# A change to a kernel

A Trainium2 kernel in raw Bass. Each change is traced through the code before it is run; then its result is given, and at the end why.

## The inputs

The reference program's inputs, by name, type and shape:

~~~text
L0_attn_X: float32 [1, 1024, 256]
L0_attn_Wq: float32 [256, 256]
L0_attn_Wk: float32 [256, 64]
L0_attn_Wv: float32 [256, 64]
L0_attn_Wo: float32 [256, 256]
L0_ffn_gate_weight: float32 [16, 256]
L0_ffn_expert_bias: float32 [16]
L0_ffn_gate_proj: float32 [16, 128, 256]
L0_ffn_up_proj: float32 [16, 128, 256]
L0_ffn_down_proj: float32 [16, 256, 128]
L0_ffn_shared_gate: float32 [128, 256]
L0_ffn_shared_up: float32 [128, 256]
L0_ffn_shared_down: float32 [256, 128]
L0_c: float32 [1, 256]
L0_wmod: float32 [256, 1536]
L1_attn_Wq: bfloat16 [4, 256, 256]
L1_attn_bq: bfloat16 [4, 256]
L1_attn_Wk: bfloat16 [4, 256, 256]
L1_attn_bk: bfloat16 [4, 256]
L1_attn_Wv: bfloat16 [4, 256, 256]
L1_attn_bv: bfloat16 [4, 256]
L1_attn_Wo: bfloat16 [4, 256, 256]
L1_attn_bo: bfloat16 [4, 256]
L1_ffn_gate_w: float32 [64, 256]
L1_ffn_gate_bias: float32 [64]
L1_ffn_w1: float32 [64, 64, 256]
L1_ffn_w2: float32 [64, 256, 64]
L1_ffn_shared_up: float32 [256, 256]
L1_ffn_shared_down: float32 [256, 256]
L1_c: float32 [1, 256]
L1_wmod: float32 [256, 1536]
~~~

## The kernel

This version passes the check below. Parts that the changes do not touch are left out, as marked.

~~~python
import concourse.bass as bass
from concourse import mybir
from concourse.alu_op_type import AluOpType as ALU
from contextlib import ExitStack
import itertools
import numpy as np
F32 = mybir.dt.float32
F32R = mybir.dt.float32r
BF16 = mybir.dt.bfloat16
I32 = mybir.dt.int32
ACT = mybir.ActivationFunctionType
AX = mybir.AxisListType
P = 128
T = 1024
D = 256
NJ = T // P
NC = D // P
HALF = 512
NH = T // HALF
BANKS = 8
EPS = 1e-5
HEADS, KV_HEADS, DH = 32, 8, 8
GQ = HEADS // KV_HEADS
# ... lines 24 to 43 left out
class Chip:
    def __init__(self, nc, ctx):
        self.nc, self.ctx = nc, ctx
        self.ps = ctx.enter_context(nc.psum_tensor("ps", [P, BANKS, HALF], F32))
        self.xT = self.sb("xT", [P, NC, T])
        self.h_hi = self.sb("h_hi", [P, NC, T], F32R)
        self.h_lo = self.sb("h_lo", [P, NC, T], F32R)
        self.ident = self.sb("ident", [P, P])
        self.mods = [self.sb(f"mod{i}", [P, 12]) for i in range(2)]
        self.part_sems = [self.sem("ln_" + s) for s in
                          ("tok", "rstd", "xna", "xnd", "back", "hi", "hf", "lo", "ord")]
        self.parts, self.marks = 0, 0
        self.warm, self.warmed = self.sb("warm", [P, 16]), 0
    def sb(self, name, shape, dt=F32, ctx=None):
# ... lines 58 to 66 stand in the diff
def mod_col(chip, layer, which, c):
    return chip.mods[layer][:, which * NC + c:which * NC + c + 1]
class Modulation:
    loaded = False
    def __init__(self, nc, chip, ctx, layer, c_cols, wmod):
        n = f"mo{layer}_"
        self.nc, self.chip, self.mod, self.c_cols, self.wmod = nc, chip, chip.mods[layer], c_cols, wmod
        self.w = chip.sb(n + "w", [P, NC, 6 * D], ctx=ctx)
        self.c_in = chip.sb(n + "c", [P, NC], ctx=ctx)
        self.c_act = chip.sb(n + "ca", [P, NC], ctx=ctx)
        self.tmp = chip.sb(n + "t", [P, 3, 2, NC], ctx=ctx)
        self.raw = chip.sb(n + "raw", [P, 6 * NC], ctx=ctx)
        self.w_in, self.c_done, self.act_done, self.mm_done, self.kept, self.ready, self.order_sem = (
            chip.sem(n + s) for s in ("w_in", "c_in", "act", "mm", "kept", "ready", "ord"))
    def load(self, sp):
        sp.dma_start(self.c_in[:], self.c_cols).then_inc(self.c_done, 16)
        sp.dma_start(self.w[:], self.wmod.rearrange("(k p) n -> p k n", p=P)).then_inc(self.w_in, 16)
    def split(self, pool):
        pass
# ... lines 86 to 99 stand in the diff
    def columns(self, dve, source, done):
        nc, tmp = self.nc, self.tmp
        order = Order(dve, self.order_sem)
        dve.wait_ge(done, 1)
        order.link(nc.vector.tensor_copy(self.mod[:], source))
        by_kind = self.mod[:].rearrange("p (w c) -> p w c", c=NC)
        scales, gates = by_kind[:, 1::3, :], by_kind[:, 2::3, :]
        sign, size, minus = (tmp[:, i] for i in range(3))
        order.mark(nc.vector.tensor_scalar(scales, scales, 1.0, None, ALU.add))
        order.mark(nc.vector.tensor_scalar(sign, gates, 0.0, None, ALU.is_ge))
        order.link(nc.vector.tensor_scalar(minus, gates, -1.0, None, ALU.mult))
        order.mark(nc.vector.tensor_scalar(sign, sign, 2.0, -1.0, ALU.mult, ALU.add))
        order.link(nc.vector.tensor_tensor(size, gates, minus, ALU.max))
        order.link(nc.vector.tensor_scalar(size, size, 0.25, None, ALU.max))
        nc.vector.tensor_tensor(gates, sign, size, ALU.mult).then_inc(self.ready, 1)
        dve.wait_ge(self.ready, 1)
def first_load(nc, chip, x, ident, others, att):
    with ExitStack() as ctx:
        xt = chip.sb("x_tok", [P, NJ, D], ctx=ctx)
# ... lines 119 to 123 left out
        def _(sp):
            sp.dma_start(chip.ident[:], ident).then_inc(id_in, 16)
# ... lines 126 to 128 left out
            for weights in others:
                weights.load(sp)
        @block.tensor
        def _(pe):
            pe.wait_ge(id_in, 16)
            for half in range(NH):
                pe.wait_ge(x_in[half], 16)
                for c in range(NC):
                    for q in range(4):
                        last = nc.tensor.transpose(chip.ps[:, half * NC + c, q * P:(q + 1) * P],
                                                   xt[:, half * 4 + q, c * P:(c + 1) * P], chip.ident[:])
                    last.then_inc(turned, 1)
        @block.gpsimd
        def _(pool):
            att.clear_rest(pool)
        @block.vector
        def _(dve):
            att.clear_some(dve)
            for half in range(NH):
                for c in range(NC):
                    dve.wait_ge(turned, half * NC + c + 1)
                    nc.vector.tensor_copy(chip.xT[:, c, half * HALF:(half + 1) * HALF],
                                          chip.ps[:, half * NC + c, :])
class NormTiles:
    def __init__(self, chip, ctx, name, xn=None, hf=None, pair=None):
        n = f"ln{name}_"
        self.xn = chip.sb(n + "xn", [P, 4, D], ctx=ctx) if xn is None else xn
        self.hf = chip.sb(n + "hf", [P, NC, HALF], ctx=ctx) if hf is None else hf
# ... lines 157 to 170 left out
class NormPart:
    STATS, INVERT = 9, 2 + 3 * RSQRT_STEPS
    def __init__(self, nc, chip, tiles, layer, shift, scale, half, token_banks, back_banks, inverts=1):
        self.nc, self.chip, self.layer, self.shift, self.scale, self.half = nc, chip, layer, shift, scale, half
# ... lines 175 to 181 left out
        self.k = chip.parts
        chip.parts += 1
        (self.tok_ready, self.rstd_ready, self.xn_act, self.xn_dve, self.back_ready,
# ... lines 185 to 189 left out
    def tokens(self, j):
        return self.chip.ps[:, self.token_banks[j // 2], (j % 2) * D:(j % 2 + 1) * D]
    def columns(self):
        return slice(self.half * HALF, (self.half + 1) * HALF)
    def turn_in(self, pe):
        for j in range(4):
            for c in range(NC):
                last = self.nc.tensor.transpose(
                    self.chip.ps[:, self.token_banks[j // 2], (j % 2) * D + c * P:(j % 2) * D + (c + 1) * P],
                    self.chip.xT[:, c, self.half * HALF + j * P:self.half * HALF + (j + 1) * P], self.chip.ident[:])
            if j % 2:
                last.then_inc(self.tok_ready, 1)
    def turn_back(self, pe):
        pe.wait_ge(self.xn_act, 2 * self.k + 2)
        pe.wait_ge(self.xn_dve, 2 * self.k + 2)
        for c in range(NC):
            for j in range(4):
                last = self.nc.tensor.transpose(self.chip.ps[:, self.back_banks[c], j * P:(j + 1) * P],
                                                self.xn[:, j, c * P:(c + 1) * P], self.chip.ident[:])
# ... lines 209 to 220 left out
    def invert(self, dve):
# ... lines 222 to 232 left out
        nc.vector.scalar_tensor_tensor(nmr, self.all_mv[:, :, 0], -1.0, rstd, ALU.mult, ALU.mult)\
            .then_inc(self.rstd_ready, self.inverts)
# ... lines 235 to 238 left out
    def scale_act(self, act):
        act.wait_ge(self.rstd_ready, self.k + 1)
# ... lines 241 to 248 left out
        chip, nc = self.chip, self.nc
# ... lines 250 to 261 left out
        chip, nc = self.chip, self.nc
# ... lines 263 to 269 left out
        chip, nc = self.chip, self.nc
        for c in range(NC):
            if c:
                dve.wait_ge(self.hf_ready, self.k + 1)
            dve.wait_ge(self.hi_ready, 3 * self.k + 2 + c)
            nc.vector.tensor_tensor(chip.h_lo[:, c, self.columns()], self.hf[:, c, :],
                                    chip.h_hi[:, c, self.columns()].bitcast(F32), ALU.subtract)\
                .then_inc(self.lo_ready, 1)
    def done(self, eng):
        eng.wait_ge(self.lo_ready, NC * self.k + NC)
def first_norm(nc, chip, parts, beside, mod):
    block_of = nc.Block()
# ... lines 282 to 288 stand in the diff
                part.turn_in(pe)
            mod.products(pe, BANKS - 1)
            pe.wait_ge(mod.ready, 1)
            for part in parts:
                part.turn_back(pe)
            chip.keep_busy(0, 3)
        @block.vector
        def _(dve):
            for part in parts:
                part.stats(dve)
            parts[-1].invert(dve)
            for part in parts:
                part.scale_dve(dve)
            mod.columns(dve, chip.ps[:, BANKS - 1, 0:6 * NC], mod.mm_done)
            for part in parts:
                part.finish_scale(dve)
            for part in parts:
                part.finish_low(dve)
        @block.scalar
        def _(act):
            mod.activate(act)
            for part in parts:
                part.scale_act(act)
            act.wait_ge(mod.ready, 1)
            for part in parts:
# ... lines 314 to 322 left out
class Attention0Weights:
    loaded = True
    def __init__(self, nc, chip, ctx, wq, wk, wv, output, rep_q, rep_k, lanes):
        self.nc = nc
        self.sources = (wq, 0, D), (wk, D, D + 64), (wv, D + 64, D + 128)
        self.constants = rep_q, rep_k, lanes
        self.raw = chip.sb("ap_w", [P, NC, D + 2 * 64], ctx=ctx)
        self.wd = [chip.sb(f"ap_wd{i}", [P, NC, 5, 2, 64], F32R, ctx) for i in range(2)]
        self.wv = [chip.sb(f"ap_wv{i}", [P, NC, 64], F32R, ctx) for i in range(2)]
        self.rk = output.out[:, 0:4, :].rearrange("p j (g n) -> p (j g) n", n=P)
        self.rk_r = chip.sb("ap_rk_r", [P, KV_HEADS, P], F32R, ctx)
        self.rq = chip.sb("ap_rq", [P, 2, P], ctx=ctx)
        self.lane = chip.sb("ap_lane", [P, 2], ctx=ctx)
        self.w_in, self.c_in, self.w_split, self.r_ready, self.v_zeroed, self.order_sem = (
            chip.sem("ap_" + s) for s in ("w", "c", "split", "r", "vz", "sord"))
    def load(self, sp):
        rep_q, rep_k, lanes = self.constants
        for w, a, b in self.sources:
            sp.dma_start(self.raw[:, :, a:b], w.rearrange("(k p) n -> p k n", p=P)).then_inc(self.w_in, 16)
# ... lines 342 to 348 stand in the diff
                for k in range(NC)]
        v = self.raw[:, :, 5 * 64:6 * 64]
# ... lines 351 to 356 stand in the diff
        order.settle()
        nc.gpsimd.tensor_tensor(self.wv[1][:], v, self.wv[0][:].bitcast(F32), ALU.subtract)\
            .then_inc(self.w_split, 1)
        pool.wait_ge(self.c_in, 48)
        pool.wait_ge(self.w_split, 1)
        order.mark(nc.gpsimd.tensor_copy(self.rk_r[:], self.rk))
        order.mark(nc.gpsimd.tensor_copy(id_r[:], ident[:]))
        order.settle()
        nc.gpsimd.tensor_copy(repq_r[:], self.rq[:]).then_inc(self.r_ready, 1)
class Attention0:
    loaded = True
    KREPS = 4
    def __init__(self, nc, chip, ctx, wq, wk, wv, output, rep_q, rep_k, lanes):
        self.nc, self.chip, self.output = nc, chip, output
# ... lines 371 to 373 left out
        self.repq_r = chip.sb("a_repq_r", [P, 2, P], F32R, ctx)
        self.id_r = chip.sb("a_id_r", [P, P], F32R, ctx)
        self.kk = [chip.sb(f"a_kk{i}", [P, GQ, T], F32R, ctx) for i in range(2)]
        self.zeroed, self.kk_done = (chip.sem("a_" + s) for s in ("zeroed", "kk_done"))
        self.weights = Attention0Weights(nc, chip, ctx, wq, wk, wv, output, rep_q, rep_k, lanes)
    def clear_some(self, dve):
        self.nc.vector.memset(self.kk[0][:].bitcast(mybir.dt.uint32), 0).then_inc(self.zeroed, 1)
    def clear_rest(self, pool):
        self.nc.gpsimd.memset(self.vall[:], 0.0).then_inc(self.weights.v_zeroed, 1)
        self.nc.gpsimd.memset(self.kk[1][:].bitcast(mybir.dt.uint32), 0).then_inc(self.zeroed, 1)
        pool.wait_ge(self.weights.v_zeroed, 1)
        self.nc.gpsimd.memset(self.vall[:, :, :, DH:DH + 1], 1.0).then_inc(self.zeroed, 1)
# ... lines 386 to 394 stand in the diff
    LEAD = 10
    KREPS = att.KREPS
    REP_STEP = 1
    SLOTS, LAG = 4, 2
    SCALE = float(DH) ** -0.5
    BLOCKS, BLOCKS_Q = GQ * NJ, GQ * NH
    SCORE_BANKS, MAX_BANKS, MAX_SIZE, PVB = (0, 2), (4, 6), (2, 1), 7
    QA_STEP, QB_STEP, TURN_STEP = 3, 6, 4
    TURN_LAST, OUT_TURN, OUT_PRODUCTS = 3, 4, 6
    ao = att.output
    with ExitStack() as ctx:
        qT, krep, vall, repq_r, id_r, out, kk = att.qT, att.krep, att.vall, att.repq_r, att.id_r, att.output.out, att.kk
        weights = att.weights
        wd, wvp, rk_r, lane = weights.wd, weights.wv, weights.rk_r, weights.lane
        hi = chip.sb("ap_hi", [P, 2, HALF], F32R, ctx)
        qa = chip.sb("ac_qa", [P, 2, HALF], F32R, ctx)
        qb = chip.sb("ac_qb", [P, 2, HALF], F32R, ctx)
        probs = chip.sb("ac_p", [P, SLOTS, GQ, HALF], ctx=ctx)
        ot = chip.sb("ac_ot", [P, 2, HALF], ctx=ctx)
        part = chip.sb("ac_mxp", [P, 2, BLOCKS], ctx=ctx)
        nm = chip.sb("ac_nm", [P, 2, 4, GQ], ctx=ctx)
        m4 = chip.sb("ac_m4", [P, 2, 4, P], F32R, ctx)
        rinv = chip.sb("ac_ri", [P, 2, 4, GQ], ctx=ctx)
# ... lines 418 to 420 left out
        m4q = m4[:].rearrange("p u q (h r) -> p u q h r", h=GQ)
# ... lines 422 to 480 left out
        for u in range(UNITS):
            for kt in range(STEPS):
                if kt == TURN_STEP and u:
                    m_place["turn", u - 1] = len(m_place), 1
                step_blocks[u, kt] = m_until(BLOCKS + LEAD + GQ * (u * STEPS + kt + 1))
# ... lines 486 to 493 left out
        def _(pe):
# ... lines 495 to 506 left out
            def job(k):
                t, half = JOBS[k]
                cols = slice(half * HALF, (half + 1) * HALF)
# ... lines 510 to 513 left out
            def values_weights():
                bank = s_bank(("v", 0))
                for half in range(NH):
                    cols = slice(half * HALF, (half + 1) * HALF)
# ... lines 518 to 521 left out
            def values_turned():
                bank, width = s_bank(("v turned", 0)), KV_HEADS * DH
                pe.wait_ge(score_free, s_place["v", 0][0] + 1)
                for j in range(NJ):
                    last = nc.tensor.transpose(ps[:, bank, j * width:(j + 1) * width],
                                               vT[:, j // 4, (j % 4) * P:(j % 4 + 1) * P],
                                               chip.ident[0:width, 0:width])
                last.then_inc(score_full, 1)
            def keys(g):
                bank = s_bank(("rep", g))
                if g == 0:
                    pe.wait_ge(weights.r_ready, 1)
                    pe.wait_ge(job_done, NH)
                for half in range(NH):
                    last = nc.tensor.matmul(ps[:, bank + half, :], rk_r[:, g, :],
                                            qT[:, 4, half * HALF:(half + 1) * HALF], start=True, stop=True)
                last.then_inc(score_full, 1)
            def spread_q(u):
                g, qh = group_of(u)
                pe.wait_ge(job_done, NH + (g // 2) * NH + qh + 1)
                nc.tensor.matmul(ps[:, s_bank(("qa", u)), :], repq_r[:, g % 2, :],
                                 qT[:, g // 2, qh * HALF:(qh + 1) * HALF], start=True, stop=True)\
                    .then_inc(score_full, 1)
            def spread_q_max(u):
# ... lines 546 to 548 left out
                nc.tensor.matmul(ps[:, bank, :], repq_r[:, g % 2, :], qT[:, g // 2, qh * HALF:(qh + 1) * HALF],
                                 start=True, stop=False)
                for q in range(4):
                    last = nc.tensor.matmul(ps[:, bank, q * P:(q + 1) * P], m4[:, u % 2, q, :], id_r[:],
                                            start=False, stop=(q == 3))
                last.then_inc(score_full, 1)
            def max_blocks(x):
                bank = m_bank(x)
                for i in range(m_place[x][1]):
# ... lines 558 to 563 left out
                    if qh == 0 and j == 0 and half == 0:
                        pe.wait_ge(att.kk_done, g * GQ + 2 * pair + tile + 1)
                    last = nc.tensor.matmul(ps[:, bank + i, :], qa[rows, u % 2, j * P:(j + 1) * P],
                                            kk[g % 2][rows, h, half * HALF:(half + 1) * HALF], start=True, stop=True)
# ... lines 568 to 578 left out
            def values(step):
# ... lines 580 to 585 left out
                for h in range(GQ):
# ... lines 587 to 590 left out
            def turn(u):
                pe.wait_ge(o_out, u + 1)
                bank = m_bank(("turn", u))
                for q in range(4):
                    last = nc.tensor.transpose(ps[:, bank, q * P:(q + 1) * P], ot[:, u % 2, q * P:(q + 1) * P],
                                               chip.ident[:])
                last.then_inc(max_full, 1)
            pe.wait_ge(weights.w_split, 1)
# ... lines 599 to 616 left out
            for u in range(UNITS):
                for kt in range(STEPS):
# ... lines 619 to 638 left out
                    if u == UNITS - 1 and kt == OUT_TURN:
                        pe.wait_ge(max_free, m_place["turn", u - 1][0] + 1)
                        ao.turn(pe, 0, T_BANKS)
                    if u == UNITS - 1 and kt >= OUT_PRODUCTS:
                        ao.product(pe, 0, kt - OUT_PRODUCTS, M_BANKS)
                    values(u * STEPS + kt - LAG)
            ao.done(pe, 0)
# ... lines 646 to 650 left out
        def _(act):
# ... lines 652 to 666 left out
            def keep_keys(g):
                n, slot, _, _ = s_place["rep", g]
                act.wait_ge(score_full, n + 1)
                if g >= KREPS:
                    act.wait_ge(att.kk_done, (g - KREPS + 1) * GQ)
# ... lines 672 to 723 left out
        def _(dve):
            order = Order(dve, order_sem)
            def join(k):
                t, half = JOBS[k]
                dve.wait_ge(score_free, s_place["job", k][0] + 1)
                nc.vector.scalar_tensor_tensor(qT[:, t, half * HALF:(half + 1) * HALF],
# ... lines 730 to 755 left out
            def outputs(u):
# ... lines 757 to 759 left out
                turned = ps[:, MAX_BANKS[n % 2], :].rearrange("p (q h r) -> p q h r", q=4, h=GQ)
                order.link(nc.vector.reciprocal(rinv[:, u % 2], turned[:, :, :, DH]))
                cols = out[:, qh * 4:(qh + 1) * 4, g * (GQ * DH):(g + 1) * (GQ * DH)]
                nc.vector.tensor_tensor(cols.rearrange("p q (h d) -> p q h d", h=GQ), turned[:, :, :, 0:DH],
                                        rinv[:, u % 2].unsqueeze(3).to_broadcast([P, 4, GQ, DH]), ALU.mult)\
# ... lines 765 to 779 left out
            ao.keep_hi(dve, nc.vector.tensor_copy, 0, T_BANKS)
            ao.keep_lo(dve, 0, T_BANKS)
            ao.residual(dve, 0, M_BANKS)
            norm.stats(dve)
            outputs(UNITS - 1)
        @block.gpsimd
        def _(pool):
            pool.wait_ge(att.zeroed, 3)
            for g in range(KV_HEADS):
                pool.wait_ge(score_free, s_place["rep", g][0] + 1)
                if g >= 2:
                    pool.wait_ge(max_free, maxima_of((g - 1) * NH - 1))
                    pool.wait_ge(score_free, exps_done((g - 1) * NH - 1, STEPS - 1))
# ... lines 793 to 798 stand in the diff
        self.out = chip.sb("a_out", [P, NJ, D], ctx=ctx)
        self.w_hi, self.w_lo = (chip.sb("ao_w" + s, [P, NC, D], F32R, ctx)[:] for s in "hl")
        self.hf = chip.sb("ao_hf", [P, NC, HALF], ctx=ctx)
        self.w_raw = self.hf[:, 0, :].rearrange("p (k n) -> p k n", k=NC)
        self.w_in, self.w_split, self.turned, self.hi_done, self.lo_done, self.mm, self.added, self.order_sem = (
            chip.sem("ao_" + s) for s in ("wi", "ws", "turned", "hi", "lo", "mm", "add", "ord"))
    def load(self, sp):
        sp.dma_start(self.w_raw, self.wo.rearrange("(k p) n -> p k n", p=P)).then_inc(self.w_in, 16)
    def split(self, eng, ops):
        order = Order(eng, self.order_sem)
        eng.wait_ge(self.w_in, 16)
        order.link(ops.tensor_copy(self.w_hi, self.w_raw))
        ops.tensor_tensor(self.w_lo, self.w_raw, self.w_hi.bitcast(F32), ALU.subtract).then_inc(self.w_split, 1)
    def columns(self, half):
        return slice(half * HALF, (half + 1) * HALF)
    def turn(self, pe, half, banks):
        for c in range(NC):
            for q in range(4):
                last = self.nc.tensor.transpose(self.chip.ps[:, banks[c], q * P:(q + 1) * P],
                                                self.out[:, half * 4 + q, c * P:(c + 1) * P], self.chip.ident[:])
# ... lines 819 to 829 left out
    def product(self, pe, half, c, banks):
        cols = self.columns(half)
        pe.wait_ge(self.w_split, 1)
# ... lines 833 to 837 left out
    def residual(self, dve, half, banks):
        for c in range(NC):
            cols = self.columns(half)
            dve.wait_ge(self.mm, half * NC + c + 1)
            self.nc.vector.scalar_tensor_tensor(self.chip.xT[:, c, cols], self.chip.ps[:, banks[c], :],
                                                mod_col(self.chip, 0, 2, c), self.chip.xT[:, c, cols],
                                                ALU.mult, ALU.add).then_inc(self.added, 1)
    def done(self, eng, half):
        eng.wait_ge(self.added, (half + 1) * NC)
def attention0_output(nc, chip, ao, parts, beside, exp, T_BANKS, M_BANKS):
    with nc.Block() as block:
        @block.sync
        def _(sp):
            exp.load(sp)
            for weights in beside:
                weights.load(sp)
# ... lines 854 to 859 stand in the diff
        @block.tensor
        def _(pe):
# ... lines 862 to 870 stand in the diff
            parts[0].invert(dve)
            ao.residual(dve, 1, M_BANKS)
            parts[0].finish_scale(dve)
            parts[1].stats(dve)
            parts[0].finish_low(dve)
        @block.scalar
        def _(act):
            ao.keep_hi(act, lambda dst, src: nc.scalar.activation(dst, src, ACT.Copy), 1, T_BANKS)
            parts[0].scale_act(act)
            parts[0].scale_rest(act)
            parts[0].finish_act(act)
class Router:
    loaded = False
    BANK = 6
    def __init__(self, nc, chip, ctx, tag, gate_w, gate_b, tri, n_experts, n_groups, top_groups, top_k, scaling):
        self.nc, self.chip, self.sources, E, G = nc, chip, (gate_w, gate_b, tri), n_experts, n_groups
# ... lines 887 to 892 left out
        (self.w_in, self.b_in, self.w_split, self.split_order, self.logit_mm, self.sig_done, self.score_turned,
         self.bias_added, self.kept, self.cw_ready, self.turned, self.ready, self.order_sem) = (
# ... lines 895 to 897 left out
        chip, E, G = self.chip, self.E, self.G
# ... lines 899 to 915 left out
    def split(self, pool):
        order = Order(pool, self.split_order)
        pool.wait_ge(self.w_in, 16)
        order.link(self.nc.gpsimd.tensor_copy(self.hi[:], self.raw[:]))
        self.nc.gpsimd.tensor_tensor(self.lo[:], self.raw[:], self.hi[:].bitcast(F32), ALU.subtract)\
            .then_inc(self.w_split, 1)
    def logits(self, pe, half):
        chip, E = self.chip, self.E
        pe.wait_ge(self.w_split, 1)
        cols = slice(half * HALF, (half + 1) * HALF)
        three_parts(chip.ps[0:E, self.BANK + half, :], self.nc,
# ... lines 927 to 929 left out
    def turn_scores(self, pe):
        for j in range(NJ):
            if j % 4 == 0:
                pe.wait_ge(self.sig_done, j // 4 + 1)
            last = self.nc.tensor.transpose(self.chip.ps[:, self.BANK, j * self.E:(j + 1) * self.E],
                                            self.scoreT[:, j * P:(j + 1) * P], self.chip.ident[0:self.E, 0:self.E])
        last.then_inc(self.score_turned, 1)
    def turn(self, pe):
        pe.wait_ge(self.cw_ready, 1)
        for j in range(NJ):
            last = self.nc.tensor.transpose(self.chip.ps[0:self.E, self.BANK + j // 4, (j % 4) * P:(j % 4 + 1) * P],
                                            self.cw[:, j, :], self.chip.ident[:])
            if j % 4 == 3:
                last.then_inc(self.turned, 1)
    def scores(self, act, half):
        act.wait_ge(self.logit_mm, half + 1)
        self.nc.scalar.activation(self.scoreT[:, half * HALF:(half + 1) * HALF],
                                  self.chip.ps[0:self.E, self.BANK + half, :], ACT.Sigmoid)\
            .then_inc(self.sig_done, 1)
    def keep_scores(self, act):
        act.wait_ge(self.bias_added, 1)
        self.nc.scalar.activation(self.score[:],
                                  self.chip.ps[:, self.BANK, 0:NJ * self.E].rearrange("p (j e) -> p j e", j=NJ), ACT.Copy)\
            .then_inc(self.kept, 1)
    def choose(self, dve, between):
# ... lines 955 to 964 left out
        turned = self.chip.ps[:, self.BANK, 0:NJ * E].rearrange("p (j e) -> p j e", j=NJ)
# ... lines 966 to 1018 left out
        dve.wait_ge(self.kept, 1)
# ... lines 1020 to 1026 left out
    def keep(self, dve):
        for half in range(NH):
            dve.wait_ge(self.turned, half + 1)
            self.nc.vector.tensor_copy(self.cwT[:, half * HALF:(half + 1) * HALF],
                                       self.chip.ps[0:self.E, self.BANK + half, :]).then_inc(self.ready, 1)
class Experts:
    loaded = False
    RAWS, CWS = 2, 4
    def __init__(self, nc, chip, ctx, tag, source, gated, n_plain, n_experts, slots, lag, looped, early, turn_after,
                 tail_ups, tail_downs, hold=None):
        self.nc, self.chip, self.source, self.gated = nc, chip, source, gated
# ... lines 1038 to 1046 left out
        self.wall = self.wup + D
# ... lines 1048 to 1056 left out
        self.w_split, self.down_mm, self.order_sem = (chip.sem(n + s) for s in ("ws", "dm", "po"))
# ... lines 1058 to 1081 left out
    def load_unit(self, sp, e, i, pos):
        slot, _ = self.place(i, pos, self.RAWS)
        if pos >= self.RAWS:
            sp.wait_ge(self.w_split, e - (self.RAWS - 1))
        sp.dma_start(self.raw[slot][:], self.source[e]).then_inc(self.w_in[slot], 16)
    def split_unit(self, pool, order, e, i, pos):
# ... lines 1088 to 1098 left out
        nc.gpsimd.tensor_tensor(w_lo[:], raw[:], w_hi[:].bitcast(F32), ALU.subtract).then_inc(self.w_split, 1)
    def load(self, sp):
        for e in range(self.RAWS):
            self.load_unit(sp, e, 0, e)
    def load_rest(self, sp):
        for e in range(self.RAWS, self.early + self.RAWS):
            self.load_unit(sp, e, 0, e)
    def split(self, pool):
        order = Order(pool, self.order_sem)
        order.link(self.nc.gpsimd.memset(self.zero[:], 0.0))
        for e in range(self.early):
            self.split_unit(pool, order, e, 0, e)
def experts(nc, chip, tag, exp, layer, router, begun, next_parts, beside=(), mod=None, out=None, a=None):
    NP, LAG, S, PRE, STATIC, CWS = exp.n_plain, exp.lag, exp.slots, exp.ahead, exp.static, exp.CWS
# ... lines 1113 to 1119 stand in the diff
        router.extend(ctx)
        if a is None:
            a = chip.sb(n + "a", [P, 2, HALF], ctx=ctx)
        t = chip.sb(n + "t", [P, S, 2, HALF], ctx=ctx)
        cwb = chip.sb(n + "cwb", [P, CWS, 2, HALF], ctx=ctx)
        hf = chip.sb(n + "hf", [P, RINGS, HALF], ctx=ctx)
        hh = chip.sb(n + "hh", [P, RINGS, HALF], F32R, ctx)
        hl = chip.sb(n + "hl", [P, RINGS, HALF], F32R, ctx)
        cw_dram = nc.dram_tensor(n + "cwd", (E, T), F32).ap()
        first_mm, up_mm, a_done, t_done, hf_done, hh_done, hl_done, cw_out, added = (
            chip.sem(n + s) for s in ("fm", "um", "a", "t", "hf", "hh", "hl", "cwo", "add"))
        cw_in = [chip.sem(f"{n}cwi{i}") for i in range(CWS)]
        if out is not None:
            turned, kept, kept_dve, stored = (chip.sem("s_" + s) for s in ("turned", "kept", "kd", "stored"))
# ... lines 1134 to 1147 left out
        def turn_out(pe, half):
            pe.wait_ge(added, NC * (half + 1))
            for j in range(4):
                for c in range(NC):
                    last = nc.tensor.transpose(
                        chip.ps[:, STORE_BANKS[half][j // 2], (j % 2) * D + c * P:(j % 2) * D + (c + 1) * P],
                        chip.xT[:, c, half * HALF + j * P:half * HALF + (j + 1) * P], chip.ident[:])
# ... lines 1155 to 1160 left out
        def _(sp):
            for e in range(exp.early + exp.RAWS, PRE + 1):
                exp.load_unit(sp, e, 0, e)
            for half in range(NH):
                cols = slice(half * HALF, (half + 1) * HALF)
                sp.wait_ge(router.ready, half + 1)
                sp.dma_start(cw_dram[:, cols], router.cwT[:, cols]).then_inc(cw_out, 16)
# ... lines 1168 to 1180 left out
            for weights in beside:
                weights.load(sp)
            if out is not None:
                for half in range(NH):
                    for i in range(2):
                        if (half, i) == (1, 0):
                            sp.wait_ge(kept_dve, 1)
                        else:
                            sp.wait_ge(kept, half * (NH - 1) + i + 1)
# ... lines 1190 to 1192 left out
        def low_part(eng, op, v, ring, source, hl_free):
            eng.wait_ge(hh_done, v + 1)
            if hl_free:
                eng.wait_ge(down_mm, v - (RINGS - 1))
            op(hl[:, ring, :], source, hh[:, ring, :].bitcast(F32), ALU.subtract).then_inc(hl_done, 1)
        @block.gpsimd
        def _(pool):
            order = Order(pool, exp.order_sem)
            if not gated:
                pool.wait_ge(router.cw_ready, 1)
            for half in range(2):
                for e in range(NP):
                    v = exp.down_index(e, half)
                    low_part(pool, nc.gpsimd.tensor_tensor, v, v % RINGS, t[:, e, half, :], v >= RINGS)
            pool.wait_ge(router.cw_ready, 1)
# ... lines 1208 to 1212 left out
            for weights in beside:
                weights.split(pool)
        @block.tensor
        def _(pe):
            def up_of(e, slot, half, u, parity, waits):
                cols = slice(half * HALF, (half + 1) * HALF)
                pe.wait_ge(w_split, e + 1)
# ... lines 1220 to 1246 left out
            def down(d, half):
                v = exp.down_index(d, half)
                down_of(d % S, half, v, v % RINGS, d == 0, d == n_units - 1)
            def body(e, i, pos):
                for half in range(2):
                    up_of(e, pos % S, half, e * 2 + half, half, True)
                    down_of((pos - LAG) % S, half, (e - LAG) * 2 + half, (2 * (pos - LAG) + half) % RINGS)
            for e in range(NP):
                up(e, 0)
            if gated:
                begun.turn_back(pe)
# ... lines 1258 to 1273 stand in the diff
                router.turn_scores(pe)
                for e in range(1, NP):
                    up(e, 1)
            for e in range(NP, STATIC):
                for half in range(2):
                    up(e, half)
                    if e - LAG >= NP:
                        down(e - LAG, half)
                if not gated and e == exp.turn_after:
                    router.turn(pe)
                if not gated and e == PRE - 1:
                    for half in range(2):
# ... lines 1286 to 1318 left out
        def _(act):
# ... lines 1320 to 1334 left out
            def high_part(v, ring, source, wait_on, count, hh_free):
                act.wait_ge(wait_on, count)
                if hh_free:
                    act.wait_ge(down_mm, v - (RINGS - 1))
                nc.scalar.activation(hh[:, ring, :], source, ACT.Copy).then_inc(hh_done, 1)
            def act_hh(d, half):
                v = exp.down_index(d, half)
                if d < NP:
                    high_part(v, v % RINGS, t[:, d, half, :], t_done, exp.up_index(d, half) + 1, v >= RINGS)
                else:
                    high_part(v, v % RINGS, hf[:, v % RINGS, :], hf_done, v - (2 * NP - 1), v >= RINGS)
            def body(e, i, pos):
                for half in range(2):
                    up_values(e * 2 + half, pos % S, half, half, True, True, e * 2 + (half - (2 * S - 1)))
                for half in range(2):
                    ring = (2 * (pos - (LAG - 1)) + half) % RINGS
                    v = e * 2 + (half - 2 * (LAG - 1))
                    high_part(v, ring, hf[:, ring, :], hf_done, v - (2 * NP - 1), True)
            if gated:
                begun.scale_act(act)
                chip.warm_up(ACT.Silu)
                mod.activate(act)
                act_up(0, 0)
                begun.finish_act(act)
                act_hh(0, 0)
                chip.warm_up(ACT.Sigmoid)
                for half in range(NH):
                    router.scores(act, half)
                chip.warm_up(ACT.Silu)
# ... lines 1364 to 1370 stand in the diff
                for e in range(1, NP):
                    act_up(e, 0)
                begun.finish_act(act)
                chip.warm_up(ACT.Sigmoid)
                for half in range(NH):
                    router.scores(act, half)
                act_up(0, 1)
                router.keep_scores(act)
                for e in range(1, NP):
                    act_up(e, 1)
            for e in range(NP, STATIC):
# ... lines 1382 to 1405 left out
            else:
# ... lines 1407 to 1412 left out
                for half, i in ((0, 0), (0, 1), (1, 1)):
                    act.wait_ge(turned, half * 2 + i + 1)
                    nc.scalar.activation(*out_tile(half, i), ACT.Copy).then_inc(kept, 1)
        @block.vector
        def _(dve):
# ... lines 1418 to 1427 left out
            def weigh(v, ring, t_slot, half, cw_slot, round_, t_count, hf_free):
                dve.wait_ge(cw_in[cw_slot], round_ * 32 + 32)
                dve.wait_ge(t_done, t_count)
                if hf_free:
                    dve.wait_ge(hl_done, v - (RINGS - 1))
                nc.vector.tensor_tensor(hf[:, ring, :], t[:, t_slot, half, :], cwb[:, cw_slot, half, :], ALU.mult)\
                    .then_inc(hf_done, 1)
            def times_cw(d, half):
                v = exp.down_index(d, half)
                cw_slot, round_ = exp.place(0, d, CWS, NP)
                weigh(v, v % RINGS, d % S, half, cw_slot, round_, exp.up_index(d, half) + 1, v >= RINGS)
            def low(d, half):
                v = exp.down_index(d, half)
                low_part(dve, nc.vector.tensor_tensor, v, v % RINGS, hf[:, v % RINGS, :], v >= RINGS)
            def body(e, i, pos):
                dpos = pos - (LAG - 1)
                for half in range(2):
                    v, ring = e * 2 + (half - 2 * (LAG - 1)), (2 * dpos + half) % RINGS
# ... lines 1446 to 1449 left out
                for half in range(2):
                    v, ring = e * 2 + (half - 2 * (LAG - 1)), (2 * dpos + half) % RINGS
                    low_part(dve, nc.vector.tensor_tensor, v, ring, hf[:, ring, :], True)
            def residual(half):
                d, cols = exp.down_index(n_units - 1, half), slice(half * HALF, (half + 1) * HALF)
                dve.wait_ge(down_mm, d + 1)
                for c in range(NC):
                    nc.vector.scalar_tensor_tensor(chip.xT[:, c, cols], chip.ps[:, c * NH + half, :],
                                                   mod_col(chip, layer, 5, c), chip.xT[:, c, cols], ALU.mult, ALU.add)\
# ... lines 1459 to 1472 left out
            router.choose(dve, between)
            router.keep(dve)
            for e, half in after:
                times_up(e, half)
            if mod:
                mod.columns(dve, mod.raw[:], mod.kept)
# ... lines 1479 to 1529 left out
class Attention1Weights:
    loaded = False
    SCALE = float(D) ** -0.5
    def __init__(self, nc, chip, ctx, matrices, biases):
        self.nc, self.matrices, self.biases = nc, matrices, biases
        self.raw = chip.sb("b_wraw", [P, 4, NC, D], BF16, ctx)
        self.b_raw = chip.sb("b_braw", [P, 4, LAYERS, NC], BF16, ctx)
        self.w = chip.sb("b_w", [P, 2, NC, D], F32R, ctx)
# ... lines 1538 to 1551 left out
    def split(self, pool):
        pool.wait_ge(self.w_in, 32)
        self.nc.gpsimd.tensor_copy(self.w[:, 1], self.raw[:, 1]).then_inc(self.w_ready, 1)
        self.nc.gpsimd.tensor_scalar(self.w[:, 0], self.raw[:, 0], self.SCALE, None, ALU.mult).then_inc(self.w_ready, 1)
def attention1(nc, chip, weights, before, after, router, exp, qk):
    ps = chip.ps
    SCALE = weights.SCALE
# ... lines 1559 to 1564 left out
    with ExitStack() as ctx:
        w_raw, b_raw, w = weights.raw, weights.b_raw, weights.w
# ... lines 1567 to 1570 left out
        v_hi = chip.sb("b_vh", [P, NJ, D], F32R, ctx)
        v_lo = chip.sb("b_vl", [P, NJ, D], F32R, ctx)
# ... lines 1573 to 1578 left out
        vo_hi = chip.sb("b_voh", [P, NC, D], F32R, ctx)
        vo_lo = chip.sb("b_vol", [P, NC, D], F32R, ctx)
        bv = chip.sb("b_bv", [P, NC], BF16, ctx)
        w_in, vo_in, b_in, w_ready = weights.w_in, weights.vo_in, weights.b_in, weights.w_ready
# ... lines 1583 to 1588 left out
        def halfcols(half):
            return slice(half * HALF, (half + 1) * HALF)
# ... lines 1591 to 1598 left out
        def _(sp):
            router.load(sp)
            exp.load(sp)
            with sp.Fori(0, LAST) as i:
                sp.wait_ge(w_ready, i * 2 + 2)
                weights.load_qk(sp, i + 1)
                sp.wait_ge(vo_mm, i + 1)
                weights.load_vo(sp, i + 1)
            exp.load_rest(sp)
        @block.gpsimd
        def _(pool):
            router.split(pool)
            pool.wait_ge(s_mm, LAST * NJ + NJ)
            exp.split(pool)
        @block.tensor
        def _(pe):
# ... lines 1615 to 1625 left out
            def fold(i, bank):
                pe.wait_ge(vo_in, i * 32 + 32)
                pe.wait_ge(bv_ready, i + 1)
                for m in range(NC):
                    for k in range(NC):
                        nc.tensor.matmul(ps[:, bank, m * D:(m + 1) * D], w_raw[:, 2, k, m * P:(m + 1) * P],
# ... lines 1632 to 1637 left out
            def project_v(half):
                for bank in range(2):
                    for u in range(2):
                        rows = slice((half * 4 + bank * 2 + u) * P, (half * 4 + bank * 2 + u + 1) * P)
                        last = two_parts(ps[:, T_BANK + bank, u * D:(u + 1) * D],
# ... lines 1643 to 1645 left out
            def layer(i, last_layer):
# ... lines 1647 to 1660 left out
                def turn(j):
# ... lines 1662 to 1666 left out
                    for kt in range(NJ):
                        last = nc.tensor.transpose(ps[:, T_BANK + kt // 4, (kt % 4) * P:(kt % 4 + 1) * P],
                                                   pr[:, j % SLOTS, kt * P:(kt + 1) * P], chip.ident[:])
# ... lines 1670 to 1736 left out
        def _(act):
# ... lines 1738 to 1743 left out
            def keep(blocks, i):
                for n, m, c, half, bank in blocks:
                    act.wait_ge(pj_mm, i * PJ + (n + 1))
                    nc.scalar.activation(qk_hi[:, m, c, halfcols(half)], ps[:, bank, :], ACT.Identity,
                                         bias=b[:, m, c:c + 1]).then_inc(pj_hi, 1)
# ... lines 1749 to 1754 left out
            def layer(i, last_layer):
# ... lines 1756 to 1773 left out
                keep(K_SECOND, i)
                keep(Q_SECOND, i)
# ... lines 1776 to 1790 left out
                if not last_layer:
# ... lines 1792 to 1794 left out
                    keep(K_FIRST, i + 1)
                    keep(Q_FIRST, i + 1)
# ... lines 1797 to 1803 left out
            keep(K_FIRST, 0)
            before.scale_act(act)
            keep(Q_FIRST, 0)
# ... lines 1807 to 1813 left out
        def _(dve):
# ... lines 1815 to 1819 left out
            def keep(blocks, i):
                for n, m, c, half, bank in blocks:
                    dve.wait_ge(pj_hi, i * PJ + (n + 1))
                    low(qk_lo[:, m, c, halfcols(half)], ps[:, bank, :], b[:, m, c:c + 1],
                        qk_hi[:, m, c, halfcols(half)], pj_lo)
# ... lines 1825 to 1844 left out
            def layer(i, last_layer):
# ... lines 1846 to 1870 left out
                def residual(half, c):
                    dve.wait_ge(o_mm, LAST * OB + (half * NC + c + 1))
                    nc.vector.scalar_tensor_tensor(chip.xT[:, c, halfcols(half)], ps[:, O_BANK + c, :],
                                                   mod_col(chip, 1, 2, c), chip.xT[:, c, halfcols(half)],
                                                   ALU.mult, ALU.add).then_inc(o_lo, 1)
                finish = residual if last_layer else low_values
                keep(K_SECOND, i)
                keep(Q_SECOND, i)
# ... lines 1879 to 1894 left out
                if last_layer:
                    order.link(nc.vector.tensor_tensor(gb[:], b[:, 2, :], chip.mods[1][:, 2 * NC:3 * NC], ALU.mult))
                    for c in range(NC):
                        order.mark(nc.vector.tensor_scalar(chip.xT[:, c, :], chip.xT[:, c, :], gb[:, c:c + 1], None,
# ... lines 1899 to 1909 left out
                if not last_layer:
                    keep(K_FIRST, i + 1)
                    keep(Q_FIRST, i + 1)
# ... lines 1913 to 1929 left out
            keep(K_FIRST, 0)
            before.finish_scale(dve)
            keep(Q_FIRST, 0)
# ... lines 1933 to 1938 left out
def two_adaln_layers_kernel(nc: bass.Bass, x, c0, wmod0, wq0, wk0, wv0, wo0, router0, router_bias0, experts0,
                            c1, wmod1, wq1, bq1, wk1, bk1, wv1, bv1, wo1, bo1, router1, router_bias1, experts1,
                            ident, rep_q, rep_k, lanes, tri, out):
    with ExitStack() as ctx:
        chip = Chip(nc, ctx)
        with ExitStack() as stage:
            output = Attention0Output(nc, chip, stage, wo0)
            tiles = [NormTiles(chip, stage, half + 2, output.out[:, half * 4:(half + 1) * 4, :], output.hf)
                     for half in range(NH)]
            with ExitStack() as inner:
                att = Attention0(nc, chip, inner, wq0, wk0, wv0, output, rep_q, rep_k, lanes)
                with ExitStack() as start:
                    mod = Modulation(nc, chip, start, 0, c0, wmod0)
                    first_load(nc, chip, x, ident, (mod, att), att)
                    pair = PairTiles(chip, start)
                    parts = [NormPart(nc, chip, NormTiles(chip, start, half, pair=pair), 0, 0, 1, half,
                                      (2 * half, 2 * half + 1), (6, 7) if half else (4, 5), inverts=2 * half)
                             for half in range(NH)]
                    first_norm(nc, chip, parts, att, mod)
                parts = [NormPart(nc, chip, tiles[0], 0, 3, 4, 0, (5, 6), (7, 4)),
                         NormPart(nc, chip, tiles[1], 0, 3, 4, 1, (1, 3), (1, 3))]
                attention0_heads(nc, chip, att, parts[0], (4, 5), (6, 4))
            weights = Attention1Weights(nc, chip, stage, (wq1, wk1, wv1, wo1), (bq1, bk1, bv1, bo1))
            with ExitStack() as inner:
                router = Router(nc, chip, inner, "0", router0, router_bias0, tri, E0, G0, TOPG0, K0, SCALE0)
                exp = Experts(nc, chip, inner, "0", experts0, True, experts0.shape[0] - E0, E0, 4, 2, 2, 2, 0, 2, 3)
                mod = Modulation(nc, chip, inner, 1, c1, wmod1)
                attention0_output(nc, chip, output, parts, (router, mod), exp, (0, 1), (2, 3))
                begun = parts[1]
                parts = [NormPart(nc, chip, tiles[0], 1, 0, 1, 0, (6, 7), (0, 2)),
                         NormPart(nc, chip, tiles[1], 1, 0, 1, 1, (4, 5), (6, 7))]
                experts(nc, chip, "0", exp, 0, router, begun, parts, (weights,), mod)
            qk = [chip.sb("b_qk" + s, [P, 2, NC, T], F32R, stage) for s in "hl"]
            router = Router(nc, chip, stage, "1", router1, router_bias1, tri, E1, G1, TOPG1, K1, SCALE1)
            exp = Experts(nc, chip, stage, "1", experts1, False, experts1.shape[0] - E1 // 2, E1, 8, 5, 3, 8, 5, 0, 4, qk)
            begun = parts[1]
            parts = [NormPart(nc, chip, tiles[0], 1, 3, 4, 0, (4, 5), (0, 2)),
                     NormPart(nc, chip, tiles[1], 1, 3, 4, 1, (1, 3), (1, 3))]
            attention1(nc, chip, weights, begun, parts, router, exp, qk)
            experts(nc, chip, "1", exp, 1, router, parts[1], parts, out=out,
                    a=tiles[0].xn.rearrange("p (u j) d -> p u (j d)", u=2))
def shape_constants():
    c = {"ident": np.eye(P, dtype=np.float32)}
    rep_q = np.zeros((P, 2, P), np.float32)
    rep_k = np.zeros((P, KV_HEADS, P), np.float32)
    for h in range(GQ):
        for d in range(DH):
            for r, (q_lo, k_lo) in enumerate(((0, 0), (0, 1), (1, 0))):
                col = h * QUAD + r * DH + d
                for b in range(2):
                    rep_q[64 * q_lo + b * GQ * DH + h * DH + d, b, col] = 1
# ... lines 1990 to 1993 left out
    for h in range(GQ):
# ... lines 1995 to 2001 left out
    last = np.concatenate([s_down[None], down]).transpose(0, 2, 1)
    return np.ascontiguousarray(np.concatenate([first(gate, s_gate), first(up, s_up), last], axis=2))
def squared_weights(w1, w2, s_up, s_down):
    i = w1.shape[1]
    up = np.concatenate([s_up.reshape(-1, i, D), w1]).reshape(-1, P, D)
    up = up.transpose(0, 2, 1).reshape(len(up), NC, P, P).transpose(0, 2, 1, 3).reshape(len(up), P, NC * P)
    down = np.concatenate([s_down.T.reshape(-1, i, D), w2.transpose(0, 2, 1)]).reshape(-1, P, D)
    return np.ascontiguousarray(np.concatenate([up, down], axis=2))
def kernel(**inputs):
# ... lines 2011 to 2032 left out
    aps["out"] = nc.dram_tensor("out_x", (1, T, D), F32, kind="ExternalOutput").ap()
# ... lines 2034 to 2036 left out
~~~

## The check

Each version is built for the chip and then run in the instruction-level simulator with its race detector on. The run must end, and the outputs must be finite and agree with the reference within bounds. A version can fail by a data race, a semaphore race, a deadlock, NaN or inf, wrong values, a read of memory that it has not written, or a refusal by the build. The simulator fills memory that was never written with NaN and refuses most reads of bytes that still belong to an earlier tile.

## Change 1, to the kernel above

~~~diff
--- before.py
+++ after.py
@@ -58,9 +58,9 @@
         return (ctx or self.ctx).enter_context(self.nc.sbuf_tensor(name, shape, dt))
     def sem(self, name):
         return self.ctx.enter_context(self.nc.semaphore(name))
-    def keep_busy(self, bank, n):
+    def keep_busy(self, bank, n, width=HALF):
         for _ in range(n):
-            self.nc.tensor.matmul(self.ps[:, bank, :], self.ident[:], self.xT[:, 0, 0:HALF], start=True, stop=True)
+            self.nc.tensor.matmul(self.ps[:, bank, 0:width], self.ident[:], self.xT[:, 0, 0:width], start=True, stop=True)
     def warm_up(self, function):
         self.nc.scalar.activation(self.warm[:, self.warmed:self.warmed + 1], self.ident[:, 0:1], function)
         self.warmed += 1
@@ -86,14 +86,15 @@
     def activate(self, act):
         act.wait_ge(self.c_done, 16)
         self.nc.scalar.activation(self.c_act[:], self.c_in[:], ACT.Silu).then_inc(self.act_done, 1)
-    def products(self, pe, bank):
+    def products(self, pe, bank, kinds=range(6)):
         pe.wait_ge(self.act_done, 1)
         pe.wait_ge(self.w_in, 16)
-        for m in range(6 * NC):
+        for m in range(kinds.start * NC, kinds.stop * NC):
             for k in range(NC):
                 last = self.nc.tensor.matmul(self.chip.ps[:, bank, m:m + 1], self.w[:, k, m * P:(m + 1) * P],
                                              self.c_act[:, k:k + 1], start=(k == 0), stop=(k == NC - 1))
-        last.then_inc(self.mm_done, 1)
+        if kinds.stop == 6:
+            last.then_inc(self.mm_done, 1)
     def keep(self, act, bank):
         act.wait_ge(self.mm_done, 1)
         self.nc.scalar.activation(self.raw[:], self.chip.ps[:, bank, 0:6 * NC], ACT.Copy).then_inc(self.kept, 1)
@@ -282,7 +283,7 @@
     with block_of as block:
         @block.gpsimd
         def _(pool):
-            beside.split(pool)
+            beside.split(pool, mod.ready)
         @block.tensor
         def _(pe):
             for part in parts:
@@ -342,7 +343,7 @@
         sp.dma_start(self.rk, rep_k).then_inc(self.c_in, 16)
         sp.dma_start(self.rq[:], rep_q).then_inc(self.c_in, 16)
         sp.dma_start(self.lane[:], lanes).then_inc(self.c_in, 16)
-    def split(self, pool, repq_r, id_r, ident):
+    def split(self, pool, repq_r, id_r, ident, columns_ready):
         nc, order = self.nc, Order(pool, self.order_sem)
         pool.wait_ge(self.w_in, 48)
         wide = [self.raw[:, k, 0:5 * 64].rearrange("p (t n) -> p t n", t=5).unsqueeze(2).to_broadcast([P, 5, 2, 64])
@@ -351,6 +352,7 @@
         for k in range(NC):
             order.mark(nc.gpsimd.tensor_copy(self.wd[0][:, k], wide[k]))
         order.link(nc.gpsimd.tensor_copy(self.wv[0][:], v))
+        pool.wait_ge(columns_ready, 1)
         for k in range(NC):
             order.mark(nc.gpsimd.tensor_tensor(self.wd[1][:, k], wide[k], self.wd[0][:, k].bitcast(F32),
                                                ALU.subtract))
@@ -386,9 +388,8 @@
     def load(self, sp):
         self.weights.load(sp)
         self.output.load(sp)
-    def split(self, pool):
-        self.weights.split(pool, self.repq_r, self.id_r, self.chip.ident)
-        self.output.split(pool, self.nc.gpsimd)
+    def split(self, pool, columns_ready):
+        self.weights.split(pool, self.repq_r, self.id_r, self.chip.ident, columns_ready)
 def attention0_heads(nc, chip, att, norm, T_BANKS, M_BANKS):
     ps = chip.ps
     UNITS, STEPS = KV_HEADS * NH, NJ
@@ -793,6 +794,10 @@
                 for h in (0, 2, 1, 3):
                     rows = slice(h * QUAD, (h + 1) * QUAD)
                     nc.gpsimd.tensor_copy(kk[g % 2][rows, h, :], krep[rows, g % KREPS, :]).then_inc(att.kk_done, 1)
+                if g == 1:
+                    pool.wait_ge(att.kk_done, 2 * GQ)
+                    ao.split(pool, nc.gpsimd)
+                    pool.wait_ge(ao.w_split, 1)
 class Attention0Output:
     def __init__(self, nc, chip, ctx, wo):
         self.nc, self.chip, self.wo = nc, chip, wo
@@ -854,6 +859,7 @@
             exp.load_rest(sp)
         @block.gpsimd
         def _(pool):
+            pool.wait_ge(parts[0].rstd_ready, parts[0].k + 1)
             exp.split(pool)
             for weights in beside:
                 weights.split(pool)
@@ -862,9 +868,11 @@
             ao.turn(pe, 1, T_BANKS)
             for c in range(NC):
                 ao.product(pe, 1, c, M_BANKS)
+            chip.keep_busy(T_BANKS[0], 3, D)
             parts[0].turn_back(pe)
             ao.done(pe, 1)
             parts[1].turn_in(pe)
+            chip.keep_busy(T_BANKS[0], 7, D)
         @block.vector
         def _(dve):
             ao.keep_lo(dve, 1, T_BANKS)
@@ -1113,7 +1121,7 @@
     gated, n_units, UPS, WUP, END = exp.gated, exp.n_units, exp.ups, exp.wup, exp.loop_end
     TU, TD = exp.tail_ups, exp.tail_downs
     w_hi, w_lo, w_split, down_mm, E = exp.w_hi, exp.w_lo, exp.w_split, exp.down_mm, exp.n_experts
-    RINGS = 4
+    RINGS, MOD_BANK = 4, 1
     n = f"e{tag}_"
     with ExitStack() as ctx:
         exp.add_slots(S, ctx)
@@ -1258,16 +1266,18 @@
                 router.logits(pe, 0)
                 begun.done(pe)
                 router.logits(pe, 1)
+                mod.products(pe, MOD_BANK, range(0, 3))
+                router.turn_scores(pe)
                 down(0, 0)
-                router.turn_scores(pe)
                 up(0, 1)
-                mod.products(pe, router.BANK + 1)
+                mod.products(pe, MOD_BANK, range(3, 6))
+                pe.wait_ge(mod.kept, 1)
                 down(0, 1)
-                pe.wait_ge(mod.kept, 1)
                 router.turn(pe)
             else:
                 router.logits(pe, 0)
                 begun.turn_back(pe)
+                chip.keep_busy(0, 5, D)
                 begun.done(pe)
                 router.logits(pe, 1)
                 up(0, 1)
@@ -1364,7 +1374,7 @@
                 router.keep_scores(act)
                 act_up(0, 1)
                 act_hh(0, 1)
-                mod.keep(act, router.BANK + 1)
+                mod.keep(act, MOD_BANK)
             else:
                 act_up(0, 0)
                 begun.scale_act(act)
~~~

### Trace

1. The hunks in order.
- `keep_busy` gains `width`: PSUM bank columns, `ident`, `xT[:, 0, 0:width]`.
- `products` gains `kinds`; `mm_done` rises only when `kinds.stop == 6`.
- `first_norm` passes `mod.ready` into `split`. The weights' split waits on it after the `wv[0]` copy. `Attention0.split` drops `output.split`.
- The head loop on gpsimd gains `ao.split` at `g == 1`, between waits on `kk_done` and `w_split`.
- `attention0_output`: gpsimd waits on `rstd_ready` first; PE gains two `keep_busy` calls on bank 0, width 256.
- `experts`: `MOD_BANK = 1`. In the gated branch the products are split in two, `turn_scores` goes before `down(0, 0)`, and the `mod.kept` wait goes before `down(0, 1)`. The other branch gains `keep_busy(0, 5, D)`. `mod.keep` reads bank 1.

2. `products` by hand. `range(6)`: m = 0..11, stop 6, one increment, as before. `range(0, 3)`: m = 0..5, no increment. `range(3, 6)`: m = 6..11, increment. So `mm_done` reaches 1 once per `Modulation`, after column 11. TensorE matmuls complete in program order by the Trainium skill's TensorE page, so that increment covers the first six columns too.

3. Can the split accumulation lose data? Each column opens with `start=(k == 0)` and closes at k = 1 before the next column opens. The PSUM page says `first_mm` clears bits over the bank, not data. Columns 0..5 are closed, so the second batch clears bits nobody needs and leaves their values. Between the batches come `down(0, 0)` and `up(0, 1)`. The residual reads `chip.ps[:, c * NH + half, :]`, so half 0 accumulates in banks 0 and 2, and half 1 in banks 1 and 3. `down(0, 0)` therefore misses bank 1. The bank of `up(0, 1)` is in left-out lines; banks 0 to 3 hold the down sums from `down(0, 0)` on.

4. Who used bank 1 before the first batch? `begun` is `parts[1]` with back banks (1, 3), so `turn_back` wrote banks 1 and 3, and ACT and DVE read them. Are those reads over? PE executes `begun.done(pe)`, a wait on `lo_ready` >= 2k + 2. The low step for c = 1 waits `hf_ready` >= k + 1 and `hi_ready` >= 3k + 3, all three increments of the part; for c = 0 it waits `hi_ready` >= 3k + 2. The reads of banks 1 and 3 feed those values, and `done` stands before `router.logits(pe, 1)` and so before the products. Closed.

5. Who uses bank 1 after? ACT's `mod.keep` reads columns 0:12 after `mm_done`, then raises `kept`. PE waits `mod.kept` directly after the second batch, and only then issues `down(0, 1)` into banks 1 and 3. No PE write to bank 1 lies in the read's window. `router.turn` no longer shares a bank with the products, so it needs no separate wait for them.

6. Can the earlier `kept` wait deadlock? ACT runs `keep_scores`, `act_up(0, 1)`, `act_hh(0, 1)`, `mod.keep`. `act_hh(0, 1)` needs `t_done`, hence `up(0, 1)`, issued before the wait. Its index is below RINGS = 4, so it needs no `down_mm`. Could DVE hold `t(0, 1)` until after `router.keep`, which needs `router.turn`? The former code put `down(0, 1)`, which consumes that `t`, before `router.turn`, so that product precedes `keep` on DVE. No cycle.

7. `turn_scores` ahead of `down(0, 0)`: it waits `sig_done`, which ACT raises after `act_hh(0, 0)` and both logits. None of these needs `down(0, 0)`. It writes bank 6 after ACT's sigmoid reads, by its own waits. The first product batch waits `act_done`, raised by `mod.activate` before `act_up(0, 0)`, and `w_in`, whose load is issued in the previous stage. Both come without PE help from later lines.

8. `first_norm`: gpsimd waits `mod.ready` >= 1. DVE raises it in `columns` after `mm_done`; PE reaches the products after `turn_in`, with no wait on gpsimd in the printed lines. One increment only, so the wait is met once. This only delays the `wd[1]` work.

9. Moved `ao.split`. It reads `w_raw`, which is `hf[:, 0, :]` of the output, loaded in `first_load` under `w_in`. Does anything overwrite `hf` before g = 1? `tiles` share `output.hf`, but the first norm has its own tiles, and `parts[0]` does only `stats` in the head stage, last on DVE. Its scaling into `hf` falls in `attention0_output`, a later block. `w_hi` and `w_lo` have their own space in `stage`. Readers: `product` waits `w_split` >= 1. Closed.

10. The waits in that loop: `kk_done` rises 4 per g, all from gpsimd, so after g = 1 it is 8 = 2 * GQ: satisfiable by its own instructions. `ao.split` waits `w_in` >= 16, links the copy, and raises `w_split`; the wait for 1 follows. PE wants `w_split` only at the last unit, kt >= 6. No cycle, and a later g merely starts later.

11. `attention0_output`, gpsimd wait: the first norm creates k = 0, 1, and only `parts[-1]` inverts, with `inverts = 2`. So `rstd_ready` is 2, `parts[0].k` is 2 and the wait is for 3. `parts[0].invert(dve)` stands in this block with increment 1, giving 3. Before it DVE runs `keep_lo` and perhaps left-out lines, fed by PE's `turn`; PE's products need `ao.w_split`, already 1. Nothing printed there needs `exp.split`. Met.

12. `keep_busy` on bank 0 there: `turn` wrote T banks (0, 1), read by `keep_hi` and `keep_lo`. The products contract both chunks of the high and low values, so PE must have waited for them; the exact wait lines are left out. The read `xT[:, 0, 0:256]` is half 0, while `residual(dve, 1)` writes columns 512..1023. `turn_back` uses (7, 4), `turn_in` (1, 3): bank 0 is otherwise idle.

13. `keep_busy(0, 5, D)` in the second experts: bank 0's earlier part, `parts[0]` with back banks (0, 2), belongs to the attention block. Here `begun` uses (1, 3), the router 6 and 7. `down(0, 0)` opens bank 0 later with a start. `xT` is written only by `residual` after the final `down_mm`, later on the same PE queue. The operands are fp32 in SBUF with 256 columns, within one bank.

14. Weighing: no fault is found. The riskiest access is the products' use of bank 1 amid `turn_back`, `mod.keep` and `down(0, 1)`; `begun.done(pe)` closes the front and `pe.wait_ge(mod.kept, 1)` the back. The remaining doubt sits in left-out lines for the up banks and the output products' waits. The forecast is a pass.

Verdict before the run: it passes the check (chance of passing: 87 in 100).

### Result

The version passed the check. It also gave the right result on a Trainium2 chip.

## Why change 1 passed

A near version failed with a data race:

~~~text
RaceCondition: Serialization hazard (Pool instruction with Q7 core 0 reading SBUF partitions 32-47 then Pool instruction with Q7 core 2 reading SBUF partitions 32-47): the earlier instruction is Pool instruction #24 and engine Pool is only synchronized with Pool instructions through #21 when the current instruction issues; two Q7 cores both reading, or both writing, the same 16 SBUF partitions at the same time can corrupt data and hang the Pool engine (seen on trn2 hardware). Make the Pool engine wait for the earlier instruction's completion before it issues the current one.
Earlier instruction:
[cut]
~~~

From that version to this one:

~~~diff
--- before.py
+++ after.py
@@ -796,5 +796,7 @@
                     nc.gpsimd.tensor_copy(kk[g % 2][rows, h, :], krep[rows, g % KREPS, :]).then_inc(att.kk_done, 1)
                 if g == 1:
+                    pool.wait_ge(att.kk_done, 2 * GQ)
                     ao.split(pool, nc.gpsimd)
+                    pool.wait_ge(ao.w_split, 1)
 class Attention0Output:
     def __init__(self, nc, chip, ctx, wo):
~~~

The riskiest place is the moved `ao.split(pool, nc.gpsimd)`, now between the per-head copies on Pool. Those copies start at `h * QUAD`; `QUAD` is set in left-out lines, and 32 fits the message and four heads over 128 partitions. The message states the rule: two Q7 cores both reading, or both writing, the same 16 partitions at once is a hazard. With cores counted from the operand's start, a copy starting at partition 32 has core 0 on 32-47. The split's operands span all 128 partitions from 0, so core 2 takes 32-47.

The near version lacked both waits, and its message names this: core 0 reading 32-47, then core 2 reading 32-47. In that loop only an h = 1 copy has core 0 on 32-47, and only the split has core 2 there; which g, and which of the split's two instructions, the cut message does not show. `pool.wait_ge(att.kk_done, 2 * GQ)` closes it: 4 increments per g give 8 after g = 1, so every copy has completed.

`pool.wait_ge(ao.w_split, 1)` guards the other side, where the g = 2, h = 2 copy would put core 0 on 64-79 after the split's core 4. No message covers that pair; removing only this wait is not run. The GPSIMD page likewise says consecutive Pool instructions are no barrier between cores.

In the kernel before the change the split followed the weights' split in `first_norm`, a different block, with no quadrant copy printed beside it.

The trace in hindsight. The outcome was right, but the decisive hazard was never examined. Step 10 recounted `kk_done` to 8 and found the two waits satisfiable, yet closed with "a later g merely starts later"; it did not ask why Pool must wait for its own copies, or which Q7 core serves which partitions. Step 14 then ranked bank 1 as riskiest.

Step 9 is false in "`parts[0]` does only `stats` in the head stage, last on DVE": `outputs(UNITS - 1)` follows `norm.stats(dve)`. Its conclusion on `hf` stands. Step 3 is false in "banks 0 to 3 hold the down sums from `down(0, 0)` on": `down(0, 0)` opens only banks 0 and 2, and bank 1 holds the products until `down(0, 1)`. It also leaves out `router.turn_scores(pe)`, which stands between the two batches and writes bank 6. Step 8 is false in "This only delays the `wd[1]` work": the `wv[1]` subtraction and the `rk_r`, `id_r` and `repq_r` copies come after the same wait.

The recounts in steps 2, 4 and 11 hold. Step 3 (bank of `up(0, 1)`), step 6 (`down_index`) and step 12 (the products' waits) rested on left-out lines; the pass shows no fault there in simulation, and the chip run gave the right result.

To carry over. When a Pool operation over all 128 partitions is moved between Pool operations that start at other partitions, work out which Q7 core serves each 16 partitions on both sides, and look for a completion wait before and after it.
